# A change to a kernel

A Trainium2 kernel in Tile. Each change is traced through the code before it is run; then its result is given, and at the end why.

## The kernel

This version passes the check below.

~~~python
from contextlib import ExitStack
import numpy as np
import concourse.bass as bass
import concourse.tile as tile
from concourse import mybir
from concourse._compat import with_exitstack
F32 = mybir.dt.float32
F32R = mybir.dt.float32r
AF = mybir.ActivationFunctionType
ALU = mybir.AluOpType
AX = mybir.AxisListType
PSUM = bass.MemoryType.PSUM
DRAM = bass.MemoryType.DRAM
P = 128
W = 64
HEADS = 4
HD = P // HEADS
PAIRS = HEADS // 2
HS = P // 2
L = 512
RPC = L // W
TPC = L // P
DI = 256
NH = DI // P
NS = 16
DTR = 8
TAPS = 4
LN_EPS = 1e-5
_VEC = ["bo", "gamma", "beta", "conv_b", "spec_br", "spec_bi"]
_VEC2 = ["dt_b", "c1_b", "D"]
COL = {n: i for i, n in enumerate(_VEC)}
COL |= {n: len(_VEC) + NH * i for i, n in enumerate(_VEC2)}
COL["c1_w"] = len(_VEC) + NH * len(_VEC2)
COL["A_log"] = COL["c1_w"] + NH * TAPS
COL["bq"] = COL["A_log"] + NH * NS
COL["bk"] = COL["bq"] + HEADS
NCOL = COL["bk"] + PAIRS
K_ID, K_HIL, K_G = 0, P, 2 * P
K_LO = K_G + W
K_SEL = K_LO + 1
NCONST = K_SEL + P
def _constants():
    w = np.arange(W)
    k = np.arange(1, W // 2)
    sin = np.sin(2 * np.pi * np.outer(w, k) / W).sum(1) * 2 / W
    hil = sin[(w[:, None] - w[None, :]) % W]
    c = np.zeros((P, NCONST), np.float64)
    c[:, K_ID : K_ID + P] = np.eye(P)
    for r in range(2):
        s = slice(r * W, (r + 1) * W)
        c[s, K_HIL + r * W : K_HIL + (r + 1) * W] = hil.T
    c[:, K_G : K_G + W] = -sin
    for j in range(2):
        c[j * HS + HD : (j + 1) * HS, K_LO] = 1.0
        c[j * HS, K_SEL : K_SEL + P] = 1.0
        c[j * HS + HD, K_SEL : K_SEL + P] = 1.0
    return c.astype(np.float32)
class Job:
    def __init__(self, gen):
        self.gen = gen
        self.done = False
        self.need = None
        self.advance(None)
    def advance(self, bank):
        try:
            self.need = self.gen.send(bank)
        except StopIteration:
            self.done = True
class Plan:
    def __init__(self, banks, buffers):
        self.t = None
        self.places = buffers
        self.seq = 0
        self.later = []
        self.jobs = []
        self.free = list(range(banks))
        self.freed = []
    def at(self, t, rank, gen):
        self.seq += 1
        self.later.append((t, rank, self.seq, gen))
    def now(self, rank, gen):
        self.at(self.t, rank, gen)
    def release(self, bank, steps=1):
        self.freed.append((self.t + steps, bank))
    def step(self, t, places):
        self.t = t
        self.places |= places
        self.free += [bank for when, bank in self.freed if when <= t]
        self.freed = [e for e in self.freed if e[0] > t]
        for e in sorted((e for e in self.later if e[0] <= t), key=lambda e: e[:3]):
            self.jobs.append((e[1], e[0], e[2], Job(e[3])))
            self.later.remove(e)
        self.jobs = sorted((j for j in self.jobs if not j[3].done), key=lambda j: j[:3])
        kept = 0
        for *_, job in self.jobs:
            bank = None
            if "B" in job.need and len(self.free) <= kept:
                continue
            if any(c != "B" and not self.places[c] for c in job.need):
                kept += "B" in job.need
                continue
            for c in job.need:
                if c == "B":
                    bank = self.free.pop(0)
                else:
                    self.places[c] -= 1
            job.advance(bank)
            while not job.done and job.need == "P" and self.places["P"]:
                self.places["P"] -= 1
                job.advance(None)
        self.jobs = [j for j in self.jobs if not j[3].done]
    def idle(self):
        return not self.jobs and not self.later
@with_exitstack
def attention_then_conv_mamba(
    ctx: ExitStack,
    tc: tile.TileContext,
    x: bass.AP,
    consts: bass.AP,
    vecs: bass.AP,
    bv: bass.AP,
    wq: bass.AP,
    wk: bass.AP,
    wvo: bass.AP,
    conv_w: bass.AP,
    spec_w: bass.AP,
    in_w: bass.AP,
    xp_w: bass.AP,
    dt_w: bass.AP,
    out_w: bass.AP,
    out: bass.AP,
):
    nc = tc.nc
    ctx.enter_context(tc.manual_schedule())
    B, C, N = x.shape
    NCH = N // L
    NT = N // P
    CHUNKS = B * NCH
    HALVES = CHUNKS * PAIRS
    SCALE = float(HD) ** -0.5
    const = ctx.enter_context(tc.tile_pool(name="const", bufs=1))
    att = ctx.enter_context(tc.tile_pool(name="att", bufs=2))
    loc = ctx.enter_context(tc.tile_pool(name="loc", bufs=2))
    dram = ctx.enter_context(tc.tile_pool(name="dram", bufs=2, space=DRAM))
    psum = ctx.enter_context(tc.tile_pool(name="psum", bufs=1, space=PSUM))
    nc.scalar.preload_act_table_set("natural_log_exp_and_others")
    wk_t = const.tile([P, HEADS, HD], F32, name="wk_t")
    bk = const.tile([P, 1], F32, name="bk")
    for h in range(HEADS):
        k, j = divmod(h, 2)
        nc.scalar.dma_start(wk_t[:, h, :], wk[k, :, j * HS : j * HS + HD])
    wat = const.tile([P, 1 + PAIRS, P], F32, name="wat_vo")
    nc.scalar.dma_start(wat[:, 0, :], wvo[0])
    for h in range(HEADS):
        k, j = divmod(h, 2)
        c = COL["bk"] + k
        nc.scalar.dma_start(
            bk[h * HD : (h + 1) * HD, :], vecs[j * HS : j * HS + HD, c : c + 1]
        )
    Wk = wk_t.rearrange("c h d -> c (h d)")
    Wv = wat[:, 0, :]
    Wo = [wat[:, 1 + k, :] for k in range(PAIRS)]
    wq_t = const.tile([P, PAIRS, 2, 2, HD], F32, name="wq_t")
    bq = const.tile([P, PAIRS], F32, name="bq")
    for h in range(HEADS):
        k, j = divmod(h, 2)
        c = COL["bq"] + h
        for r in range(2):
            nc.scalar.dma_start(wq_t[:, k, j, r, :], wq[h, :, j * HS : j * HS + HD])
            nc.scalar.dma_start(
                bq[j * HS + r * HD : j * HS + (r + 1) * HD, k : k + 1],
                vecs[j * HS : j * HS + HD, c : c + 1],
            )
    Wq = [wq_t[:, k].rearrange("c j r d -> c (j r d)") for k in range(PAIRS)]
    nc.gpsimd.tensor_scalar(wq_t, wq_t, SCALE, None, ALU.mult)
    nc.gpsimd.tensor_scalar(bq, bq, SCALE, None, ALU.mult)
    cst = const.tile([P, K_SEL], F32, name="cst")
    nc.scalar.dma_start(cst, consts[:, :K_SEL])
    sel_f = loc.tile([P, P], F32, tag="sg0", name="sel_f", bufs=1)
    nc.scalar.dma_start(sel_f, consts[:, K_SEL:])
    bvk = const.tile([P, PAIRS], F32, name="bvk")
    nc.vector.memset(wat[:, 1:, :], 0.0)
    nc.vector.memset(bvk, 0.0)
    for h in range(HEADS):
        row = h % 2 * HS
        hs = slice(h * HD, (h + 1) * HD)
        nc.scalar.dma_start(wat[row : row + HD, 1 + h // 2, :], wvo[1, hs, :])
        nc.scalar.dma_start(
            bvk[row : row + HD, h // 2 : h // 2 + 1], bv[0:1, hs].rearrange("o c -> c o")
        )
    vec = const.tile([P, NCOL], F32, name="vec")
    nc.scalar.dma_start(vec, vecs)
    cw = const.tile([P, 9, P], F32, name="cw")
    nc.scalar.dma_start(cw, conv_w)
    inw = const.tile([P, 2 * DI], F32, name="inw")
    nc.scalar.dma_start(inw, in_w)
    xpw = const.tile([P, NH, DTR + 2 * NS], F32, name="xpw")
    nc.scalar.dma_start(xpw, xp_w.rearrange("(h p) r -> p h r", p=P))
    dtw = const.tile([DTR, DI], F32, name="dtw")
    nc.scalar.dma_start(dtw, dt_w)
    outw = const.tile([P, NH, P], F32, name="outw")
    nc.scalar.dma_start(outw, out_w.rearrange("(h p) o -> p h o", p=P))
    spw = loc.tile([P, 2, 2 * P], F32, tag="sgz", name="spw", bufs=1)
    nc.scalar.dma_start(spw, spec_w.rearrange("(k c) o -> c k o", c=P))
    def col(name, k=0):
        return vec[:, COL[name] + k : COL[name] + k + 1]
    in_lo = cst[:, K_LO : K_LO + 1]
    ident = cst[:, K_ID : K_ID + P]
    hilbert = cst[:, K_HIL : K_HIL + P]
    minus_lo = const.tile([P, 1], F32, name="minus_lo")
    sel = const.tile([P, P], F32R, name="sel")
    ones = const.tile([P, 1], F32, name="ones")
    nc.vector.memset(ones, 1.0)
    minus_one = const.tile([P, 1], F32, name="minus_one")
    nc.vector.memset(minus_one, -1.0)
    g = const.tile([P, 3, P], F32, name="g")
    g_flip, g_hil, g_fliphil = (g[:, k, :] for k in range(3))
    sbias = const.tile([P, W], F32, name="sbias")
    negA = const.tile([P, NH * NS], F32, name="negA")
    bo = const.tile([P, 1], F32, name="bo")
    def constants_of_attention():
        yield ""
        nc.vector.tensor_scalar(minus_lo, in_lo, -1.0, None, ALU.mult)
        nc.vector.tensor_copy(sel, sel_f)
    def constants_of_the_rest():
        yield ""
        half = loc.tile([P, 2, 2 * P], F32, tag="sg1", name="half", bufs=1)
        nc.vector.tensor_scalar(half, spw, 0.5, None, ALU.mult)
        rr, ir = half[:, 0, :P], half[:, 0, P:]
        ri, ii = half[:, 1, :P], half[:, 1, P:]
        yield ""
        g_id = loc.tile([P, P], F32, tag="ob", name="g_id", bufs=1)
        nc.gpsimd.tensor_tensor(g_id, rr, ii, ALU.add)
        nc.gpsimd.tensor_tensor(cw[:, 4, :], cw[:, 4, :], g_id, ALU.add)
        nc.gpsimd.tensor_tensor(g_flip, rr, ii, ALU.subtract)
        nc.gpsimd.tensor_tensor(g_hil, ri, ir, ALU.subtract)
        nc.gpsimd.tensor_tensor(g_fliphil, ri, ir, ALU.add)
        yield ""
        nc.vector.tensor_scalar(sbias, cst[:, K_G : K_G + W], col("spec_bi"), None, ALU.mult)
        nc.vector.tensor_tensor(sbias[:, 0:1], sbias[:, 0:1], col("spec_br"), ALU.add)
        nc.scalar.activation(negA, vec[:, COL["A_log"] : COL["A_log"] + NH * NS], AF.Exp)
        yield ""
        nc.vector.tensor_scalar(negA, negA, -1.0, None, ALU.mult)
        bank = yield "PB"
        pb = bank_tile(bank, [P, 1], "pb")
        for k in range(PAIRS):
            nc.tensor.matmul(pb, Wo[k], bvk[:, k : k + 1], start=k == 0, stop=k == PAIRS - 1)
        yield "D"
        plan.release(bank, 2)
        nc.vector.tensor_tensor(bo, pb, col("bo"), ALU.add)
    KK = [
        [const.tile([P, L], F32R, name=f"K_{k}_{i}") for i in range(NCH)] for k in range(PAIRS)
    ]
    VA = [const.tile([P, TPC, HEADS, HD + 1], F32, name=f"V_{i}") for i in range(NCH)]
    oz = [const.tile([P, L], F32, name=f"oz{k}") for k in range(PAIRS)]
    for k in range(PAIRS):
        nc.gpsimd.memset(oz[k], 0.0)
    state = const.tile([P, NH * NS], F32, name="state")
    carry = const.tile([P, NH, TAPS - 1], F32, name="carry")
    rows = [slice(j * HS, (j + 1) * HS) for j in range(2)]
    used = [slice(j * HS, j * HS + HD + 1) for j in range(2)]
    plan = Plan(2, {"x": 2, "f": 1})
    def bank_tile(bank, shape, name):
        return psum.tile(shape, F32, tag=f"m{bank}", name=name)
    def load_x(c, tag, bufs):
        t = att.tile([P, L], F32, tag=tag, name=f"{tag}_{c}", bufs=bufs)
        b, i = divmod(c, NCH)
        nc.sync.dma_start(t, x[b, :, i * L : (i + 1) * L])
        return t
    kd, vd = {}, {}
    def project_kv(b, i):
        nm = f"{b}_{i}"
        yield "x"
        xk = load_x(b * NCH + i, "xk", 2)
        yield ""
        yield ""
        bank = yield "PB"
        pk = bank_tile(bank, [P, L], f"pk_{nm}")
        nc.tensor.matmul(pk, Wk, xk, start=True, stop=True)
        yield "DA"
        plan.release(bank, 2)
        hi = att.tile([P, L], F32R, tag="khi", name=f"khi_{nm}")
        lo = att.tile([P, L], F32R, tag="klo", name=f"klo_{nm}")
        nc.scalar.activation(hi, pk, AF.Identity, bias=bk)
        nc.vector.scalar_tensor_tensor(lo, pk, bk, hi, ALU.add, ALU.subtract)
        yield ""
        kd[b, i] = dram.tile([PAIRS * 2, 2, HD, L], F32, tag="kd", name=f"kd_{nm}", bufs=NCH + 2)
        nc.sync.dma_start(kd[b, i][:, 0], hi.bitcast(F32))
        nc.sync.dma_start(kd[b, i][:, 1], lo.bitcast(F32))
        bank = yield "PB"
        pv = bank_tile(bank, [P, TPC, HEADS, HD], f"pv_{nm}")
        for t in range(TPC):
            nc.tensor.matmul(
                pv[:, t].rearrange("p h d -> p (h d)"),
                xk[:, t * P : (t + 1) * P],
                Wv,
                start=True,
                stop=True,
            )
        plan.places["x"] += 1
        yield "A"
        plan.release(bank)
        vst = att.tile([P, TPC, HEADS, HD + 1], F32, tag="vst", name=f"vst_{nm}", bufs=1)
        nc.gpsimd.memset(vst[:, :, :, HD:], 1.0)
        nc.scalar.activation(vst[:, :, :, :HD], pv, AF.Copy)
        yield ""
        vd[b, i] = dram.tile([P, TPC, HEADS, HD + 1], F32, tag="vd", name=f"vd_{nm}", bufs=NCH + 2)
        nc.sync.dma_start(vd[b, i], vst)
    def place_k(b, k, i):
        while (b, i) not in vd:
            yield ""
        have["K", k, i] = b
        nc.sync.dma_start(
            KK[k][i].bitcast(F32),
            kd[b, i][2 * k : 2 * k + 2].rearrange("j s d l -> (j s d) l"),
        )
    def place_v(b, i):
        while (b, i) not in vd:
            yield ""
        have["V", i] = b
        nc.sync.dma_start(VA[i], vd[b, i])
    have = {}
    QT, MX = {}, {}
    xqs = {}
    def load_q(c):
        yield ""
        xqs[c] = load_x(c, "xq", 2)
    def project_q(H):
        c, k = divmod(H, PAIRS)
        yield ""
        bank = yield "PB"
        pq = bank_tile(bank, [P, L], f"pq_{H}")
        nc.tensor.matmul(pq, Wq[k], xqs[c], start=True, stop=True)
        yield "DA"
        plan.release(bank, 2)
        q = att.tile([P, 2, L], F32R, tag="Q", name=f"Q_{H}", bufs=3)
        bias = bq[:, k : k + 1]
        nc.scalar.activation(q[:, 1, :], pq, AF.Identity, bias=bias)
        nc.vector.scalar_tensor_tensor(q[:, 0, :], pq, bias, q[:, 1, :], ALU.add, ALU.subtract)
        QT[H] = q
    part = {}
    def scores_for_max(H, s):
        k = H % PAIRS
        m, t = divmod(s, TPC)
        assert have["K", k, m] == H // PAIRS // NCH
        if s == 0:
            part[H] = att.tile([P, TPC, 2, NCH], F32, tag="part", name=f"part_{H}")
        tag = "s2" if H == 0 and s % 2 else "s1"
        sc = psum.tile([P, 2, L], F32, tag=tag, name=f"s1_{H}_{s}")
        for n in range(2):
            for j in range(2):
                nc.tensor.matmul(
                    sc[:, j, :],
                    QT[H][rows[j], n, t * P : (t + 1) * P],
                    KK[k][m][rows[j], :],
                    start=n == 0,
                    stop=n == 1,
                )
        nc.vector.tensor_reduce(part[H][:, t, :, m], sc, AX.X, ALU.max)
    def maxima(H):
        bank = yield "B"
        mx = att.tile([P, TPC, 2], F32, tag="mx", name=f"mx_{H}")
        nc.vector.tensor_reduce(mx, part.pop(H), AX.X, ALU.max)
        wide = att.tile([P, TPC, 2, HS], F32, tag="wide", name=f"wide_{H}", bufs=1)
        for t in range(TPC):
            nc.gpsimd.tensor_copy(
                wide[:, t], mx[:, t].unsqueeze(2).to_broadcast([P, 2, HS])
            )
        yield ""
        yield ""
        pm = bank_tile(bank, [P, L], f"pm_{H}")
        for t in range(TPC):
            nc.tensor.transpose(
                pm[:, t * P : (t + 1) * P], wide[:, t].rearrange("p j d -> p (j d)"), ident
            )
        yield ""
        plan.release(bank, 2)
        mhi = att.tile([P, L], F32R, tag="th", name=f"mhi_{H}", bufs=1)
        mm = att.tile([P, L], F32R, tag="MX", name=f"MX_{H}")
        nc.scalar.activation(mhi, pm, AF.Copy, scale=-1.0)
        nc.vector.scalar_tensor_tensor(mm, mhi, minus_lo, pm, ALU.mult, ALU.subtract)
        MX[H] = mm
    es, po = {}, {}
    def scores_for_exp(H, m):
        k = H % PAIRS
        i, t = divmod(m, TPC)
        assert have["K", k, i] == H // PAIRS // NCH
        s = psum.tile([P, 2, L], F32, tag="s2", name=f"s2_{H}_{m}")
        for n, mov in enumerate((QT[H][:, 0, :], QT[H][:, 1, :], MX[H])):
            for j in range(2):
                nc.tensor.matmul(
                    s[:, j, :],
                    sel[rows[j], :] if n == 2 else KK[k][i][rows[j], t * P : (t + 1) * P],
                    mov[rows[j], :],
                    start=n == 0,
                    stop=n == 2,
                )
        e = att.tile([P, 2, L], F32, tag="e", name=f"e_{H}_{m}", bufs=3)
        nc.scalar.activation(e, s, AF.Exp)
        es[H, m] = e
    def times_values(H, m):
        k = H % PAIRS
        i, t = divmod(m, TPC)
        assert have["V", i] == H // PAIRS // NCH
        if m == 0:
            po[H] = psum.tile([P, L], F32, tag="o", name=f"po_{H}")
        e = es.pop((H, m))
        for j in range(2):
            nc.tensor.matmul(
                po[H][used[j], :],
                VA[i][:, t, 2 * k + j, :],
                e[:, j, :],
                start=m == 0,
                stop=m == NT - 1,
            )
        if m == NT - 1:
            p = po.pop(H)
            nc.scalar.activation(oz[k][used[0], :], p[used[0], :], AF.Identity)
            nc.vector.tensor_copy(oz[k][used[1], :], p[used[1], :])
    def normalise(H, t0):
        k = H % PAIRS
        yield ""
        zd = dram.tile([2, L], F32, tag="zd", name=f"zd_{H}")
        for j in range(2):
            nc.sync.dma_start(zd[j : j + 1, :], oz[k][j * HS + HD : j * HS + HD + 1, :])
        yield ""
        zc = att.tile([P, 2 * L // P], F32, tag="zc", name=f"zc_{H}")
        nc.sync.dma_start(zc, zd.rearrange("h (a c) -> (h a) c", c=2 * L // P))
        yield ""
        yield ""
        nc.vector.reciprocal(zc, zc)
        rd = dram.tile([2, L], F32, tag="rd", name=f"rd_{H}")
        nc.sync.dma_start(rd.rearrange("h (a c) -> (h a) c", c=2 * L // P), zc)
        yield ""
        r = att.tile([P, L], F32, tag="r", name=f"rz_{H}", bufs=1)
        for j in range(2):
            nc.sync.dma_start(r[rows[j], :], rd[j : j + 1, :].to_broadcast([HS, L]))
        yield ""
        yield ""
        nc.gpsimd.tensor_tensor(oz[k], oz[k], r, ALU.mult)
        if k == PAIRS - 1:
            plan.at(t0, 0, output_projection(H // PAIRS))
    xrs = {}
    def load_residual(c):
        yield ""
        xrs[c] = load_x(c, "xr", 1)
    def output_projection(c):
        xr = xrs.pop(c)
        yield "A"
        nc.scalar.activation(xr, xr, AF.Identity, bias=bo)
        bank = yield "PB"
        py = bank_tile(bank, [P, TPC, P], f"py_{c}")
        for t in range(TPC):
            if t == TPC // 2:
                yield "P"
            ts = slice(t * P, (t + 1) * P)
            for k in range(PAIRS):
                nc.tensor.matmul(py[:, t, :], oz[k][:, ts], Wo[k], start=k == 0, stop=False)
            nc.tensor.matmul(py[:, t, :], xr[:, ts], ident, start=False, stop=True)
        yield "D"
        st = att.tile([P, TPC, nc.vector.BN_STATS_DIM], F32, tag="st", name=f"st_{c}")
        mv = att.tile([P, TPC, nc.vector.BN_AGGR_DIM], F32, tag="mv", name=f"mv_{c}")
        for t in range(TPC):
            nc.vector.bn_stats(st[:, t, :], py[:, t, :])
        for t in range(TPC):
            nc.vector.bn_aggr(mv[:, t, :], st[:, t, :])
        v = att.tile([P, TPC], F32, tag="v", name=f"v_{c}")
        r = att.tile([P, TPC], F32, tag="rs", name=f"r_{c}")
        q = att.tile([P, TPC], F32, tag="q", name=f"q_{c}")
        nc.vector.tensor_scalar(v, mv[:, :, 1], LN_EPS, None, ALU.add)
        yield ""
        nc.scalar.activation(q, v, AF.Ln)
        nc.scalar.activation(r, q, AF.Exp, scale=-0.5)
        yield ""
        nc.gpsimd.tensor_tensor(q, r, r, ALU.mult)
        nc.gpsimd.tensor_tensor(q, q, v, ALU.mult)
        nc.gpsimd.tensor_scalar(q, q, -0.5, 1.5, ALU.mult, ALU.add)
        nc.gpsimd.tensor_tensor(r, r, q, ALU.mult)
        yield ""
        yield ""
        yield "D"
        plan.release(bank, 2)
        xh = loc.tile([P, TPC, P], F32, tag="xh", name=f"xh_{c}", bufs=2)
        XH[c] = xh
        for t in range(TPC):
            nc.vector.tensor_scalar(
                xh[:, t, :],
                py[:, t, :],
                mv[:, t, 0:1],
                r[:, t : t + 1],
                ALU.subtract,
                ALU.mult,
            )
    XH = {}
    def sigmoid(z, tag, nm):
        a = loc.tile([P, L], F32, tag=tag, name=f"sg_{nm}", bufs=1)
        yield "A"
        nc.scalar.activation(a, z, AF.Abs)
        yield "A"
        nc.scalar.activation(a, a, AF.Exp, scale=-1.0)
        bank = yield "AB"
        ln = bank_tile(bank, [P, L], f"ln_{nm}")
        nc.scalar.activation(ln, a, AF.Ln, bias=ones)
        yield "D"
        plan.release(bank, 2)
        nc.vector.scalar_tensor_tensor(a, z, 0.0, ln, ALU.min, ALU.subtract)
        yield "A"
        nc.scalar.activation(a, a, AF.Exp)
        return a
    xps, xss, dts, us, accs, gates, xds, bcds = ({} for _ in range(8))
    def inner(c):
        return xps[c][:, 1 : RPC + 1, 1 : W + 1]
    def mamba_input(c):
        i = c % NCH
        while c not in XH:
            yield ""
        yield ""
        xp = loc.tile([P, RPC + 2, W + 2], F32, tag="xp", name=f"xp_{c}", bufs=2)
        xps[c] = xp
        nc.gpsimd.memset(xp[:, :, 0 : W + 2 : W + 1], 0.0)
        if i == 0:
            nc.gpsimd.memset(xp[:, 0, 1 : W + 1], 0.0)
            nc.gpsimd.memset(state, 0.0)
            nc.gpsimd.memset(carry, 0.0)
        if i == NCH - 1:
            nc.gpsimd.memset(xp[:, RPC + 1, 1 : W + 1], 0.0)
        bank = yield "PB"
        pt = bank_tile(bank, [P, TPC, P], f"pt_{c}")
        for t in range(TPC):
            nc.tensor.transpose(pt[:, t, :], XH[c][:, t, :], ident)
        yield "A"
        plan.release(bank)
        nc.scalar.activation(
            inner(c),
            pt.rearrange("p t (r w) -> p (t r) w", w=W),
            AF.Identity,
            scale=col("gamma"),
            bias=col("beta"),
        )
        if i:
            nc.scalar.activation(xp[:, 0, 1 : W + 1], xps[c - 1][:, RPC, 1 : W + 1], AF.Copy)
            nc.scalar.activation(xps[c - 1][:, RPC + 1, 1 : W + 1], xp[:, 1, 1 : W + 1], AF.Copy)
            edges.add(c - 1)
        if i == NCH - 1:
            edges.add(c)
        xss[c], dts[c], us[c] = {}, {}, {}
        for hf in range(NH):
            plan.now(1, scan_input(c, hf))
        plan.now(2, spectral(c))
    def scan_input(c, hf):
        bank = yield "PB"
        pi = bank_tile(bank, [P, RPC, W], f"pi_{c}_{hf}")
        nc.tensor.matmul(pi, inw[:, hf * P : (hf + 1) * P], inner(c), start=True, stop=True)
        yield "A"
        plan.release(bank)
        xi = loc.tile([P, L + TAPS - 1], F32, tag=f"sg{hf}", name=f"xi_{c}_{hf}", bufs=1)
        nc.scalar.activation(xi[:, : TAPS - 1], carry[:, hf, :], AF.Copy)
        nc.scalar.activation(xi[:, TAPS - 1 :], pi.rearrange("p r w -> p (r w)"), AF.Identity)
        nc.scalar.activation(carry[:, hf, :], xi[:, L:], AF.Copy)
        s = loc.tile([P, L], F32, tag=f"xs{hf}", name=f"xs_{c}_{hf}", bufs=1)
        bank = yield "DB"
        ps = bank_tile(bank, [P, L], f"conv_{c}_{hf}")
        nc.vector.tensor_scalar(
            ps, xi[:, :L], col("c1_w", hf * TAPS), col("c1_b", hf), ALU.mult, ALU.add
        )
        for k in range(1, TAPS):
            yield "D"
            nc.vector.scalar_tensor_tensor(
                s if k == TAPS - 1 else ps,
                xi[:, k : k + L],
                col("c1_w", hf * TAPS + k),
                ps,
                ALU.mult,
                ALU.add,
            )
        plan.release(bank, 2)
        a = yield from sigmoid(s, f"sg{hf}", f"{c}_x{hf}")
        nc.gpsimd.tensor_tensor(s, s, a, ALU.mult)
        yield ""
        xss[c][hf] = s
        if len(xss[c]) == NH:
            plan.now(1, scan_bc(c))
    def scan_bc(c):
        bank = yield "PB"
        pd = bank_tile(bank, [DTR + 2 * NS, L], f"pd_{c}")
        for hf in range(NH):
            nc.tensor.matmul(pd, xpw[:, hf, :], xss[c][hf], start=hf == 0, stop=hf == NH - 1)
        yield "A"
        plan.release(bank)
        xd = loc.tile([DTR + 2 * NS, L], F32, tag="xd", name=f"xd_{c}", bufs=1)
        nc.scalar.activation(xd, pd, AF.Copy)
        yield ""
        bcds[c] = dram.tile([2 * NS, L], F32, tag="bc_d", name=f"bcd_{c}")
        nc.sync.dma_start(bcds[c], xd[DTR:, :])
        for hf in range(NH):
            plan.now(1, scan_dt(c, hf, xd))
    def scan_dt(c, hf, xd):
        bank = yield "PB"
        pdt = bank_tile(bank, [P, L], f"pdt_{c}_{hf}")
        nc.tensor.matmul(
            pdt, dtw[:, hf * P : (hf + 1) * P], xd[:DTR, :], start=True, stop=True
        )
        yield "A"
        plan.release(bank)
        z = loc.tile([P, L], F32, tag=f"dt{hf}", name=f"dt_{c}_{hf}")
        nc.scalar.activation(z, pdt, AF.Identity, bias=col("dt_b", hf))
        e = loc.tile([P, L], F32, tag=f"sg{hf}", name=f"spe_{c}_{hf}", bufs=1)
        yield "A"
        nc.scalar.activation(e, z, AF.Abs)
        yield "A"
        nc.scalar.activation(e, e, AF.Exp, scale=-1.0)
        yield "A"
        u = loc.tile([P, L], F32, tag=f"u{hf}", name=f"u_{c}_{hf}")
        w = u
        nc.scalar.activation(w, e, AF.Identity, bias=ones)
        bank = yield "AB"
        ln = bank_tile(bank, [P, L], f"lnw_{c}_{hf}")
        nc.scalar.activation(ln, w, AF.Ln)
        yield "DA"
        plan.release(bank, 2)
        nc.scalar.activation(w, w, AF.Identity, bias=minus_one)
        nc.vector.scalar_tensor_tensor(z, z, 0.0, ln, ALU.max, ALU.add)
        nc.gpsimd.tensor_tensor(e, w, e, ALU.subtract)
        nc.gpsimd.tensor_tensor(z, z, e, ALU.subtract)
        nc.gpsimd.tensor_tensor(u, z, xss[c][hf], ALU.mult)
        dts[c][hf] = z
        us[c][hf] = u
        for _ in range(3):
            yield ""
        yield "A"
        nc.scalar.activation(xss[c][hf], xss[c][hf], AF.Copy, scale=col("D", hf))
        scaled.add((c, hf))
    def gate(c):
        gates[c] = [None, None]
        for hf in range(NH):
            bank = yield "PB"
            pz = bank_tile(bank, [P, RPC, W], f"pz_{c}_{hf}")
            nc.tensor.matmul(
                pz, inw[:, DI + hf * P : DI + (hf + 1) * P], inner(c), start=True, stop=True
            )
            yield "A"
            plan.release(bank)
            z = loc.tile([P, L], F32, tag=f"zg{hf}", name=f"zg_{c}_{hf}", bufs=1)
            nc.scalar.activation(z, pz.rearrange("p r w -> p (r w)"), AF.Identity)
            a = yield from sigmoid(z, "sgz", f"{c}_z{hf}")
            nc.gpsimd.tensor_tensor(z, z, a, ALU.mult)
            gates[c][hf] = z
    dA, db, bcs, scaled = {}, {}, {}, set()
    def scan_load(c, n):
        bc = loc.tile([P, 2, L], F32, tag="bc", name=f"bc_{c}_{n}", bufs=3)
        nc.sync.dma_start(bc, bcds[c][n::NS, :].partition_broadcast(P))
        bcs[c, n] = bc
    def scan_decay(c, v):
        n, hf = divmod(v, NH)
        k = hf * NS + n
        tag = "o" if plan.t >= HALVES * NT + 2 and v % 2 else "dA"
        dA[c, v] = psum.tile([P, L], F32, tag=tag, name=f"dA_{c}_{k}")
        nc.scalar.activation(dA[c, v], dts[c][hf], AF.Exp, scale=negA[:, k : k + 1])
    def scan_input_term(c, v, engine):
        n, hf = divmod(v, NH)
        db[c, v] = loc.tile([P, L], F32, tag="db", name=f"db_{c}_{hf * NS + n}")
        engine.tensor_tensor(db[c, v], us[c][hf], bcs[c, n][:, 0, :], ALU.mult)
    def scan_state(c, v):
        n, hf = divmod(v, NH)
        k = hf * NS + n
        assert (c, hf) in scaled
        hs = loc.tile([P, L], F32, tag="hs", name=f"hs_{c}_{k}")
        nc.vector.tensor_tensor_scan(
            hs, dA.pop((c, v)), db.pop((c, v)), state[:, k : k + 1], ALU.mult, ALU.add
        )
        nc.gpsimd.tensor_copy(state[:, k : k + 1], hs[:, L - 1 :])
        nc.gpsimd.tensor_tensor(hs, hs, bcs[c, n][:, 1, :], ALU.mult)
        if c >= CHUNKS - 2:
            if v == 0:
                late = psum.tile([P, NH, L], F32, tag=f"s{CHUNKS - c}", name=f"acc_{c}")
                for h in range(NH):
                    accs[c, h] = late[:, h, :]
            if n == 0:
                nc.tensor.matmul(accs[c, hf], ident, xss[c][hf], start=True, stop=False)
            nc.tensor.matmul(accs[c, hf], ident, hs, start=False, stop=n == NS - 1)
        elif n == 0:
            acc = loc.tile([P, L], F32, tag=f"acc{hf}", name=f"acc_{c}_{hf}")
            accs[c, hf] = acc
            nc.gpsimd.tensor_tensor(acc, xss[c][hf], hs, ALU.add)
        else:
            nc.gpsimd.tensor_tensor(accs[c, hf], accs[c, hf], hs, ALU.add)
    hxs, yms, edges, wd, ymd = {}, {}, set(), {}, {}
    def spectral(c):
        b, i = divmod(c, NCH)
        bank = yield "PB"
        p1 = bank_tile(bank, [P, TPC, P], f"p1_{c}")
        for t in range(TPC):
            nc.tensor.matmul(p1[:, t, :], XH[c][:, t, :], hilbert, start=True, stop=True)
        yield "A"
        plan.release(bank)
        hx = loc.tile([P, L], F32, tag="hx", name=f"hx_{c}", bufs=2)
        hxs[c] = hx
        nc.scalar.activation(
            hx, p1.rearrange("p t c -> p (t c)"), AF.Copy, scale=col("gamma")
        )
        bank = yield "PB"
        pw = bank_tile(bank, [P, RPC, W], f"pw_{c}")
        nc.tensor.matmul(pw, g_flip, inner(c), start=True, stop=False)
        yield "P"
        nc.tensor.matmul(
            pw.rearrange("p r w -> p (r w)"), g_fliphil, hx, start=False, stop=True
        )
        yield "A"
        plan.release(bank)
        w = loc.tile([P, L], F32, tag="w", name=f"w_{c}", bufs=1)
        nc.scalar.activation(w, pw.rearrange("p r w -> p (r w)"), AF.Copy)
        yield ""
        if i == 0:
            wd[b] = dram.tile([P, N], F32, tag="wd", name=f"wd_{b}")
        nc.sync.dma_start(wd[b][:, i * L : (i + 1) * L], w)
    def convolve(c):
        i = c % NCH
        while c not in edges or c not in hxs:
            yield ""
        bank = yield "PB"
        pf = bank_tile(bank, [P, RPC, W], f"pf_{c}")
        for k in range(9):
            if k:
                yield "P"
            dy, dx = divmod(k, 3)
            nc.tensor.matmul(
                pf, cw[:, k, :], xps[c][:, dy : dy + RPC, dx : dx + W], start=k == 0, stop=False
            )
        flat = pf.rearrange("p r w -> p (r w)")
        yield "P"
        nc.tensor.matmul(flat, g_hil, hxs.pop(c), start=False, stop=True)
        yield "A"
        plan.release(bank)
        ym = loc.tile([P, L], F32, tag="ym", name=f"ym_{c}", bufs=2)
        yms[c] = ym
        nc.scalar.activation(ym, flat, AF.Identity, bias=col("conv_b"))
        if i == 0:
            nc.gpsimd.tensor_tensor(ym[:, :W], ym[:, :W], sbias, ALU.add)
    def load_flipped(c):
        b, i = divmod(c, NCH)
        wr = loc.tile([P, RPC, W], F32, tag="wr", name=f"wr_{c}", bufs=1)
        src = wd[b].rearrange("p (r w) -> p r w", w=W)
        if i:
            r0 = W - RPC * (i + 1) + 1
            nc.sync.dma_start(wr, src[:, r0 : r0 + RPC, :])
        else:
            nc.sync.dma_start(wr[:, : RPC - 1, :], src[:, W - RPC + 1 :, :])
            nc.sync.dma_start(wr[:, RPC - 1 :, :], src[:, :1, :])
        return wr
    def add_flipped(ob, wr):
        o = ob.rearrange("p (r w) -> p r w", w=W)
        nc.gpsimd.tensor_tensor(o[:, :, 1:], o[:, :, 1:], wr[:, ::-1, :0:-1], ALU.add)
        nc.gpsimd.tensor_tensor(o[:, :, :1], o[:, :, :1], wr[:, ::-1, :1], ALU.add)
    def scan_output(c):
        b, i = divmod(c, NCH)
        late = i < NCH // 2
        yield "f"
        while not all(gates[c]) or c not in yms:
            yield ""
        for hf in range(NH):
            if c >= CHUNKS - 2:
                acc = loc.tile([P, L], F32, tag=f"acc{hf}", name=f"acc_{c}_{hf}")
                nc.vector.tensor_tensor(acc, accs[c, hf], gates[c][hf], ALU.mult)
                accs[c, hf] = acc
            else:
                nc.gpsimd.tensor_tensor(accs[c, hf], accs[c, hf], gates[c][hf], ALU.mult)
        if not late:
            wr = load_flipped(c)
        yield ""
        yield ""
        bank = yield "PB"
        pf = bank_tile(bank, [P, L], f"py1_{c}")
        for hf in range(NH):
            if hf:
                yield "P"
            nc.tensor.matmul(
                pf, outw[:, hf, :], accs[c, hf], start=hf == 0, stop=hf == NH - 1
            )
        yield "D"
        plan.release(bank, 2)
        ob = loc.tile([P, L], F32, tag="ob", name=f"ob_{c}", bufs=1)
        nc.vector.tensor_tensor(ob, yms.pop(c), pf, ALU.add)
        if late:
            yield ""
            ymd[c] = dram.tile([P, L], F32, tag="ymd", name=f"ymd_{c}", bufs=NCH)
            nc.sync.dma_start(ymd[c], ob)
        else:
            add_flipped(ob, wr)
            yield ""
            yield ""
            nc.sync.dma_start(out[b, :, i * L : (i + 1) * L], ob)
        plan.places["f"] += 1
    def flips(c):
        b, i = divmod(c, NCH)
        yield "f"
        ob = loc.tile([P, L], F32, tag="ob", name=f"ob2_{c}", bufs=1)
        nc.sync.dma_start(ob, ymd[c])
        wr = load_flipped(c)
        yield ""
        yield ""
        add_flipped(ob, wr)
        yield ""
        yield ""
        nc.sync.dma_start(out[b, :, i * L : (i + 1) * L], ob)
        plan.places["f"] += 1
    LEAD = 7
    SLOT = PAIRS * NT
    LAG = 2 * SLOT + 16
    STATES = NH * NS
    for b in range(B):
        t0 = (b * NCH - 1) * SLOT + 5
        for i in range(NCH):
            plan.at((b - 1) * NCH * SLOT + i * SLOT + 40 if b else 6 - SLOT + i, 0, project_kv(b, i))
            for k in range(PAIRS):
                plan.at(t0 + k * NT + i * TPC, 0, place_k(b, k, i))
            plan.at(t0 + NT + 1 + i * TPC, 0, place_v(b, i))
    plan.at(-20, 0, constants_of_attention())
    plan.at(-4, 2, constants_of_the_rest())
    for H in range(HALVES):
        if H % PAIRS == 0:
            plan.at((H - 1) * NT - LEAD - 24, 0, load_q(H // PAIRS))
        plan.at((H - 1) * NT - LEAD - 14, 0, project_q(H))
        plan.at(H * NT - LEAD, 0, maxima(H))
        plan.at((H + 1) * NT + 1, 0, normalise(H, (H + 1) * NT + 9))
    for c in range(CHUNKS):
        t0 = (c + 1) * SLOT
        plan.at(t0, 0, load_residual(c))
        plan.at(t0 + 16, 1, mamba_input(c))
        plan.at(t0 + SLOT + 30, 3, convolve(c))
        plan.at(c * SLOT + LAG + 6, 3, gate(c))
        plan.at((c + 1) * SLOT + LAG + 2, 0, scan_output(c))
    for b in range(B):
        for i in range(NCH // 2):
            plan.at((b + 1) * NCH * SLOT + 44 + 10 * i, 4, flips(b * NCH + NCH // 2 - 1 - i))
    t = 6 - SLOT
    end = (CHUNKS + 3) * SLOT
    while t < end or not plan.idle():
        H, m = divmod(t, NT)
        if 0 <= H < HALVES:
            scores_for_exp(H, m)
        h1, s1 = divmod(t + LEAD, NT)
        if 0 <= h1 + 1 < HALVES:
            scores_for_max(h1 + 1, s1)
        H, m = divmod(t - 1, NT)
        last = m == NT - 1
        if last and 0 <= H < HALVES:
            times_values(H, m)
        c, s = divmod(t - LAG, SLOT)
        odd = s % 2 == 1
        if -1 <= c < CHUNKS:
            v = c * STATES + s // 2
            if not odd:
                if v >= 0:
                    scan_state(*divmod(v, STATES))
            else:
                if 0 <= v + 1 < CHUNKS * STATES:
                    scan_decay(*divmod(v + 1, STATES))
                if 0 <= v + 2 < CHUNKS * STATES:
                    late = t > HALVES * NT
                    scan_input_term(
                        *divmod(v + 2, STATES), nc.vector if late else nc.gpsimd
                    )
                n = v // NH + 3
                if s % 4 == 3 and 0 <= n < CHUNKS * NS:
                    scan_load(*divmod(n, NS))
        if t < -LEAD or t > HALVES * NT:
            plan.step(t, {"D": 4, "P": 4, "A": 4})
        elif odd:
            plan.step(t, {"D": 2, "P": 2, "A": 2})
        else:
            plan.step(t, {"D": 0, "P": 0, "A": 1})
        if not last and 0 <= H < HALVES:
            times_values(H, m)
        t += 1
def kernel(**inputs):
    import concourse.bacc as bacc
    from concourse.bass_utils import run_bass_kernel_spmd
    a = {k: np.asarray(v) for k, v in inputs.items()}
    l0 = {k[8:]: v for k, v in a.items() if k.startswith("L0_conv_")}
    l1 = {k[8:]: v for k, v in a.items() if k.startswith("L1_conv_")}
    B, C, H, Wd = a["x"].shape
    def halves(v):
        v = v.reshape(NH, P, -1)
        return v.transpose(1, 0, 2).reshape(P, -1)
    def spread(w, heads, behind=0.0):
        w = w.reshape(-1, HEADS, HD)
        s = np.zeros((HEADS // heads, w.shape[0], 2, HS), w.dtype)
        for h in range(HEADS):
            s[h // heads, :, h % 2, :HD] = w[:, h]
            s[h // heads, :, h % 2, HD] = behind
        return s.reshape(HEADS // heads, -1, P)
    vecs = np.concatenate(
        [
            np.stack(
                [
                    l0["bo"],
                    l0["gamma"],
                    l0["beta"],
                    l1["conv_spatial_b"],
                    l1["conv_spectral_b"][:P],
                    l1["conv_spectral_b"][P:],
                ],
                axis=1,
            ),
            halves(l1["dt_proj_b"]),
            halves(l1["conv1d_b"]),
            halves(l1["D"]),
            halves(l1["conv1d_w"]),
            halves(l1["A_log"]),
            spread(l0["bq"], 1)[:, 0].T,
            spread(l0["bk"], 2, 1.0)[:, 0].T,
        ],
        axis=1,
    )
    arrays = {
        "x": a["x"].reshape(B, C, H * Wd),
        "consts": _constants(),
        "vecs": vecs,
        "bv": l0["bv"].reshape(1, P),
        "wq": spread(l0["Wq"], 1),
        "wk": spread(l0["Wk"], 2),
        "wvo": np.stack([l0["Wv"], l0["Wo"]]),
        "conv_w": l1["conv_spatial_w"].transpose(1, 2, 3, 0).reshape(P, 9, P),
        "spec_w": l1["conv_spectral_w"].reshape(2 * P, 2 * P).T,
        "in_w": l1["in_proj_w"].T,
        "xp_w": l1["x_proj_w"].T,
        "dt_w": l1["dt_proj_w"].T,
        "out_w": l1["out_proj_w"].T,
    }
    arrays = {f"in_{k}": np.ascontiguousarray(v) for k, v in arrays.items()}
    nc = bacc.Bacc("TRN2", target_bir_lowering=False, num_devices=1)
    args = [
        nc.dram_tensor(k, v.shape, mybir.dt.from_np(v.dtype), kind="ExternalInput").ap()
        for k, v in arrays.items()
    ]
    out = nc.dram_tensor("out", (B, C, H * Wd), F32, kind="ExternalOutput").ap()
    with tile.TileContext(nc) as tc:
        attention_then_conv_mamba(tc, *args, out)
    r = run_bass_kernel_spmd(nc, [arrays], core_ids=[0])
    return r.results[0]["out"].reshape(B, C, H, Wd)
~~~

## The check

Each version is built for the chip and then run in the instruction-level simulator with its race detector on. The run must end, and the outputs must be finite and agree with the reference within bounds. A version can fail by a data race, a semaphore race, a deadlock, NaN or inf, wrong values, a read of memory that it has not written, or a refusal by the build. The simulator fills memory that was never written with NaN and refuses most reads of bytes that still belong to an earlier tile. Tile gives a tile its slot at its first write; tiles of one tag take their slots in the order in which the code first writes them, while other ready work may be reordered; a deadlock over slots is found when the kernel is built.

## Change 1, to the kernel above

~~~diff
--- before.py
+++ after.py
@@ -211,6 +211,8 @@
     sel = const.tile([P, P], F32R, name="sel")
     ones = const.tile([P, 1], F32, name="ones")
     nc.vector.memset(ones, 1.0)
+    zero = const.tile([P, 1], F32, name="zero")
+    nc.vector.memset(zero, 0.0)
     minus_one = const.tile([P, 1], F32, name="minus_one")
     nc.vector.memset(minus_one, -1.0)
     g = const.tile([P, 3, P], F32, name="g")
@@ -520,7 +522,6 @@
         nc.gpsimd.memset(xp[:, :, 0 : W + 2 : W + 1], 0.0)
         if i == 0:
             nc.gpsimd.memset(xp[:, 0, 1 : W + 1], 0.0)
-            nc.gpsimd.memset(state, 0.0)
             nc.gpsimd.memset(carry, 0.0)
         if i == NCH - 1:
             nc.gpsimd.memset(xp[:, RPC + 1, 1 : W + 1], 0.0)
@@ -646,10 +647,25 @@
             nc.gpsimd.tensor_tensor(z, z, a, ALU.mult)
             gates[c][hf] = z
     dA, db, bcs, scaled = {}, {}, {}, set()
+    spare = [((HALVES - 1) * NT + 1, KK[0][i : i + 2]) for i in range(0, NCH, 2)]
+    spare += [(HALVES * NT + 2, KK[1][i : i + 2]) for i in range(0, NCH, 2)]
+    spare += [(HALVES * NT + 2, VA[i : i + 2]) for i in range(0, NCH, 2)]
+    taken = {}
+    def flat(t):
+        return t.bitcast(F32) if len(t.shape) == 2 else t.rearrange("p t h d -> p (t h d)")[:, :L]
     def scan_load(c, n):
-        bc = loc.tile([P, 2, L], F32, tag="bc", name=f"bc_{c}_{n}", bufs=3)
-        nc.sync.dma_start(bc, bcds[c][n::NS, :].partition_broadcast(P))
-        bcs[c, n] = bc
+        if spare and plan.t >= spare[0][0]:
+            taken[c, n] = spare.pop(0)[1]
+            bcs[c, n] = [flat(t) for t in taken[c, n]]
+            for k in range(2):
+                nc.sync.dma_start(
+                    bcs[c, n][k].unsqueeze(1),
+                    bcds[c][k * NS + n : k * NS + n + 1, :].partition_broadcast(P),
+                )
+        else:
+            bc = loc.tile([P, 2, L], F32, tag="bc", name=f"bc_{c}_{n}", bufs=3)
+            nc.sync.dma_start(bc, bcds[c][n::NS, :].partition_broadcast(P))
+            bcs[c, n] = [bc[:, k, :] for k in range(2)]
     def scan_decay(c, v):
         n, hf = divmod(v, NH)
         k = hf * NS + n
@@ -659,17 +675,24 @@
     def scan_input_term(c, v, engine):
         n, hf = divmod(v, NH)
         db[c, v] = loc.tile([P, L], F32, tag="db", name=f"db_{c}_{hf * NS + n}")
-        engine.tensor_tensor(db[c, v], us[c][hf], bcs[c, n][:, 0, :], ALU.mult)
+        engine.tensor_tensor(db[c, v], us[c][hf], bcs[c, n][0], ALU.mult)
     def scan_state(c, v):
         n, hf = divmod(v, NH)
         k = hf * NS + n
         assert (c, hf) in scaled
         hs = loc.tile([P, L], F32, tag="hs", name=f"hs_{c}_{k}")
         nc.vector.tensor_tensor_scan(
-            hs, dA.pop((c, v)), db.pop((c, v)), state[:, k : k + 1], ALU.mult, ALU.add
+            hs,
+            dA.pop((c, v)),
+            db.pop((c, v)),
+            state[:, k : k + 1] if c % NCH else zero,
+            ALU.mult,
+            ALU.add,
         )
         nc.gpsimd.tensor_copy(state[:, k : k + 1], hs[:, L - 1 :])
-        nc.gpsimd.tensor_tensor(hs, hs, bcs[c, n][:, 1, :], ALU.mult)
+        nc.gpsimd.tensor_tensor(hs, hs, bcs[c, n][1], ALU.mult)
+        if hf == NH - 1 and (c, n) in taken:
+            spare.append((plan.t + 6, taken.pop((c, n))))
         if c >= CHUNKS - 2:
             if v == 0:
                 late = psum.tile([P, NH, L], F32, tag=f"s{CHUNKS - c}", name=f"acc_{c}")
@@ -833,6 +856,7 @@
         for i in range(NCH // 2):
             plan.at((b + 1) * NCH * SLOT + 44 + 10 * i, 4, flips(b * NCH + NCH // 2 - 1 - i))
     t = 6 - SLOT
+    loaded = 0
     end = (CHUNKS + 3) * SLOT
     while t < end or not plan.idle():
         H, m = divmod(t, NT)
@@ -861,8 +885,12 @@
                         *divmod(v + 2, STATES), nc.vector if late else nc.gpsimd
                     )
                 n = v // NH + 3
-                if s % 4 == 3 and 0 <= n < CHUNKS * NS:
+                if s % 4 == 3 and loaded <= n < CHUNKS * NS:
                     scan_load(*divmod(n, NS))
+                    loaded = n + 1
+                elif spare[0][0] <= t and loaded < CHUNKS * NS and loaded // NS in bcds:
+                    scan_load(*divmod(loaded, NS))
+                    loaded += 1
         if t < -LEAD or t > HALVES * NT:
             plan.step(t, {"D": 4, "P": 4, "A": 4})
         elif odd:
~~~

### Trace

1. Hunks in order.
   - New const tile `zero` [P,1], memset on Vector.
   - `memset(state, 0.0)` leaves `mamba_input`.
   - `spare`, `taken`, `flat` and a new `scan_load`: dead K and V tiles become extra landing buffers beside tag "bc" (bufs=3). `bcs` now holds two [P,L] views.
   - `scan_input_term` and `scan_state` take those views. The scan's initial value is `zero` when `c % NCH == 0`. Finished spare pairs return with time `plan.t + 6`.
   - The main loop gets `loaded` and an `elif` that loads ahead.

2. Sizes. `load_flipped` fixes a 64×64 image, so N=4096, NCH=8, NT=32, SLOT=64, LAG=144, STATES=32. B is not printed. B=2 is used for numbers (CHUNKS=16, HALVES=32); the tail shifts by whole batches otherwise.

3. Space for `zero`. Bytes per partition: const 69,992, att 56,352, loc 85,176, in all 211,520. The usable space is about 208 KiB, so about 1,300 remain. Some twenty tiny tiles rounded to 32 bytes cost about 500 more, and `zero` 32. It fits.

4. Is `state` read unwritten? At chunk 0 of a batch the scan reads `zero`. Then `tensor_copy(state[:, k : k + 1], hs[:, L - 1 :])` writes every column k, and the next chunk reads those. The initial operand is still a [P,1] fp32 SBUF operand. Closed.

5. Views. A K tile is [P,512] F32R, and `bitcast(F32)` is already a DMA destination in `place_k`. A V tile flattens to 4·4·33=528, cut to 512. The source is one row broadcast to [P,1,L] against `unsqueeze(1)`. The name `flat` in `convolve` is local to that generator. Shapes agree.

6. Are K and V dead when taken? KK[0] is last read by H=30, m=31 at t=991; its spare time is 993. KK[1] is last read at t=1023 and VA at t=1024; their time is 1026. All readers are emitted earlier, and Tile adds the cross-engine waits. No race here.

7. Could `spare[0][0]` meet an empty list? Twelve pairs start. Entries return as each spare-held n finishes, one per four steps, while the scarce phase pops one per four. At each pop the next entry is already appended. No empty list appears in the run below.

8. Which clock does each test use? The loop tests `spare[0][0] <= t`, but `scan_load` tests `plan.t >= spare[0][0]`. It runs before `plan.step(t, ...)`, so `plan.t` is t−1. When the front entry equals t, the loop decides to load ahead and `scan_load` falls to the `else`, taking a "bc" slot. All spare times that matter are odd (993, and `plan.t + 6` with plan.t odd), and ahead loads occur at odd t, so equality really occurs.

9. First trip, t=993: t−LAG=849, c=13, s=17, v=424. The last ordinary load was n=214, so loaded=215. The `elif` holds, plan.t=992 is below 993, and "bc" gets 215 while 212, 213 and 214 hold its slots. The last reader of 212 is the multiply for v=425, emitted at t=994. The load therefore stands in code before the reads that free its slot. Between the two only `plan.step(993)` runs; each job spaces a DMA from its compute user by later steps. This one probably just waits.

10. Middle trips. Loads 216–219 take KK[0] at t=995–1001. Loads 220–222 use "bc" normally at 1015–1023. Load 223 at 1027 takes KK[1]. If chunk 14's `bcds` exists, 224 onward go one per two steps: eleven pairs to 1049, then returned ones. At 1059 the front entry is 227's, time 1059: equality again, and 239 goes to "bc". Those slots are free, since 222 ended at t=1034.

11. Chunk 15. Its `bcds` appears after `mamba_input` at 1040 and the chain through `scan_bc`, with two banks: ideally about 1058, later under contention; the exact step cannot be fixed without running the plan. Take loading from 1071. Spares 227–232 serve 240–245. Then at 1083 the entry has time 1083, so 246 goes to "bc"; 248 at 1087; 250 at 1091. The slots now hold 239, 246 and 248, so 250 waits for 239, whose last read is v=479 at t=1102. Then 252 at 1095 waits for 246, read last near t=1130. An earlier start meets the shortage sooner; only a start after about 1083 avoids it.

12. Does that wait close a cycle? `scan_load` issues on `nc.sync`. Behind load 252 on that queue come `flips` (scheduled at 1098) and `load_flipped(14)` from `scan_output` at 1106. `add_flipped` reads their tiles on `nc.gpsimd`, before the gpsimd multiply of v=493 near t=1130. Thus load 252 waits for that multiply, the multiply sits behind `add_flipped`, and `add_flipped` waits for a DMA behind load 252. If each queue keeps code order under `tc.manual_schedule()`, this is a cycle.

13. Could another order break it? Tile may move other ready work past a stalled first write, which would let the flipped loads go ahead. How far manual scheduling permits that is not printed. The kernel's own `plan.places["f"]` guards single-slot tags so that first writes follow readers in code, which suggests code order matters. That is an inference.

14. Remaining places. `bcds` rows are written before the ahead load, by `loaded // NS in bcds`. Each `taken` pair returns only after the hf=1 multiply has been emitted. Values match the old load, so wrong values are unlikely.

15. Weighing. Memory reuse and data are sound. The mismatched clocks in step 8 overcommit "bc", with readers later in code and a queue loop through gpsimd. The forecast is a deadlock found at build, not certain because ready work may be reordered.

Verdict before the run: it deadlocks (chance of passing: 42 in 100).

### Result

The version deadlocked.

~~~text
DeadlockException: Deadlock detected!
Tile bc_31_6_54288 (needed by I-54289, InstDMACopy from kernel.py::667) is waiting for a slot of tag 'bc' of pool 'loc' (bufs=3); all of that tag's slots are held by bc_30_15_54129, bc_31_2_54209, bc_31_4_54255.
Tile hs_30_27_54353 (needed by I-54354, InstTensorScalarPtr from kernel.py::684) is waiting for a slot of tag 'hs' of pool 'loc' (bufs=2); all of that tag's slots are held by hs_30_11_54342, hs_30_26_54330.
Tile dA_30_28_54373 (needed by I-54374, InstActivation from kernel.py::674) is waiting for a slot of tag 'o' of pool 'psum' (bufs=1); all of that tag's slots are held by dA_30_27_54347.
If the tiles on a line above must be live at the same time, raise bufs= for their tag or give some of them another tag.
  line 965, in kernel: with tile.TileContext(nc) as tc:
~~~

## Trying a fix

Step 8 found this: at equality the loop's `t` admits an ahead load that `plan.t` sends to "bc". Here bc_31_6 waits on bc_30_15, whose last reader comes later in code. The ahead test must use the allocator's clock, `plan.t`; ordinary loads already keep three slots sufficient.

~~~diff
--- before.py
+++ after.py
@@ -889,5 +889,5 @@
                     scan_load(*divmod(n, NS))
                     loaded = n + 1
-                elif spare[0][0] <= t and loaded < CHUNKS * NS and loaded // NS in bcds:
+                elif spare[0][0] <= plan.t and loaded < CHUNKS * NS and loaded // NS in bcds:
                     scan_load(*divmod(loaded, NS))
                     loaded += 1
~~~

Every ahead load now gets a spare pair. An ordinary load of n comes after the last read of n-3, so three "bc" slots suffice. `plan.t` is set before this branch is first reached. Spares return every four steps and ripen after six, so the list should keep an unripe entry and never be empty. Shifted loads could reveal another queue cycle or a race that the deadlock hid, but their readers precede them in code, so a pass is likely. Chance of passing: 88 in 100.

The patched version passed the check.

The patched version passed and was not run on a chip. The patch cures the fault for the check: an ahead load is now admitted and placed by the same clock. It gives up ahead loads into "bc" and the equality step, so such a load waits for a later odd step. The pass shows that `spare[0][0]` met no empty list at the checked shape, and says nothing of another shape. The test in `scan_load` was another place to mend.

## Why change 1 failed

A tile waits for a free slot of its tag, as the message itself states, so under `tc.manual_schedule()` the reads that free a slot must not depend on work queued behind the load. Before the change the three "bc" slots were safe because n was loaded only after the last multiply that read n−3. The link through `flips` and `add_flipped` on gpsimd remains likely; the message names no such pair.

On a chip. The build stops while the instructions are being ordered, so no program exists and nothing reaches a chip.

The trace in hindsight. Step 8 decided it, and step 10's 239 is the slot holder that the message names first. Step 2's B=2 was an assumption; the names show chunks 30 and 31 in place of 14 and 15. Step 9's "only `plan.step(993)` runs" is false: `times_values` at t=993 and `scores_for_exp` at t=994 also stand between, though neither issues on `nc.sync`. Step 10's "eleven pairs to 1049, then returned ones" is off: four of those eleven are the KK[0] pairs already returned by 216–219, though the times hold.

Step 11, "Take loading from 1071", was a guess: the names fit 1063, from which 242, 244 and 246 fall to "bc" at 1067, 1071 and 1075. Also in step 11, "only a start after about 1083 avoids it" is false: a start at 1079 gives only 250, 252 and 254, at 1099, 1103 and 1111, and 239 is released at 1102.

Step 12, "load 252 waits", is false: 246 is the one that blocks, and the stuck hs tiles belong to v=21 to 23 of chunk 30, before v=493.

Step 13's doubt is settled: no reordering broke the cycle. The gpsimd link stays an inference. The patched version, which changes one clock test, bears out step 8.

To carry over. When a change loads ahead into a fixed ring with a fallback to other buffers, check that the test admitting a load and the test choosing its buffer read the same clock, and that each fallback into the ring either finds its slot released earlier in code or waits only for reads that depend on nothing queued behind the load.
